# A change to a kernel

A Trainium2 kernel in Tile for eight cores. Each change is traced through the code before it is run; then its result is given, and at the end why.

## The inputs

From the reference program:

~~~python
kernel_name = 'mk_xattn_ffn_d1_seqx_r8_02c0a2'
~~~

The reference program's inputs, by name, type and shape, before any split over the cores:

~~~text
x: bfloat16 [4, 256, 128]
ctx_512: bfloat16 [4, 64, 64]
L0_xattn_Wk: bfloat16 [128, 128]
L0_xattn_bk: bfloat16 [128]
L0_xattn_Wq: bfloat16 [128, 128]
L0_xattn_bq: bfloat16 [128]
L0_xattn_Wv: bfloat16 [128, 128]
L0_xattn_bv: bfloat16 [128]
L0_xattn_Wck: bfloat16 [64, 128]
L0_xattn_bck: bfloat16 [128]
L0_xattn_Wcq: bfloat16 [128, 128]
L0_xattn_bcq: bfloat16 [128]
L0_xattn_Wcv: bfloat16 [64, 128]
L0_xattn_bcv: bfloat16 [128]
L0_xattn_Wp: bfloat16 [128, 128]
L0_xattn_bp: bfloat16 [128]
L0_ffn_Wr: bfloat16 [128, 32]
L0_ffn_br: bfloat16 [32]
L0_ffn_Wg_s: bfloat16 [128, 64]
L0_ffn_bg_s: bfloat16 [64]
L0_ffn_Wu_s: bfloat16 [128, 64]
L0_ffn_bu_s: bfloat16 [64]
L0_ffn_Wd_s: bfloat16 [64, 128]
L0_ffn_bd_s: bfloat16 [128]
L0_ffn_Wg: bfloat16 [32, 128, 64]
L0_ffn_bg: bfloat16 [32, 64]
L0_ffn_Wu: bfloat16 [32, 128, 64]
L0_ffn_bu: bfloat16 [32, 64]
L0_ffn_Wd: bfloat16 [32, 64, 128]
L0_ffn_bd: bfloat16 [32, 128]
~~~

## The kernel

This version passes the check below.

~~~python
import ml_dtypes
import numpy as np
from concourse import bass, mybir
from concourse.libnrt import PhysicalAddress, get_dma_mask_from_physical
from concourse.replica_groups import logical_to_physical_core_id
ACT = mybir.ActivationFunctionType
ALU = mybir.AluOpType
AX = mybir.AxisListType
BF = mybir.dt.bfloat16
F32 = mybir.dt.float32
NE = 8
EPS = 1e-5
P_ = "L0_xattn_"
F_ = "L0_ffn_"
def input_shard_spec():
    batch = ("core_a", "core_b")
    return {"x": (batch, None, None), "ctx_512": (batch, None, None)}
def parity_table():
    t = np.zeros((8, 128, 320), np.float32)
    for r in range(8):
        a = r % 2
        t[r, :, 0:128] = np.eye(128) * (1 - a)
        t[r, :, 128:256] = np.eye(128) * a
        pp, q = np.arange(64)[:, None], np.arange(64)[None, :]
        t[r, 0:64, 256:320] = pp <= q
        t[r, 64:128, 256:320] = pp <= q - (1 - a)
    return t.astype(ml_dtypes.bfloat16)
def static_table():
    t = np.zeros((128, 132), np.float32)
    t[:, 0:128] = np.eye(128)
    for hh in range(4):
        t[:, 128 + hh] = (np.arange(128) % 32) // 8 == hh
    return t.astype(ml_dtypes.bfloat16)
def chunk_table():
    t = np.zeros((128, 2, 4, 128), np.float32)
    for c in range(4):
        for z in range(2):
            for kk in range(4):
                t[32 * (2 * (c % 2) + z) + 16 * z + 4 * c + kk, c // 2, kk, :] = 1
    return t.reshape(128, 1024).astype(ml_dtypes.bfloat16)
def kernel(tc, ins, outs):
    nc = tc.nc
    PE, V, A, G, SP = nc.tensor, nc.vector, nc.scalar, nc.gpsimd, nc.sync
    out = outs[0]
    ptab = nc.inline_tensor(parity_table(), name="ptab")
    stab = nc.inline_tensor(static_table(), name="stab")
    ctab = nc.inline_tensor(chunk_table(), name="ctab")
    X, F = (lambda n: ins[P_ + n]), (lambda n: ins[F_ + n])
    with (
        tc.sbuf_pool(name="w", bufs=1) as wp,
        tc.psum_pool(name="ps", bufs=1) as ps,
        tc.manual_schedule(),
    ):
        def sb(shape, name, dt=BF):
            return wp.tile(shape, dt, name=name)
        def pt(bank, shape, name, dt=F32):
            return ps.tile(shape, dt, name=name, offset=2048 * bank)
        def load(eng, src, shape, name):
            t = sb(shape, name)
            eng.dma_start(out=t[:], in_=src)
            return t
        def mm(o, l, r, start=True, stop=True, **kw):
            return PE.matmul(o, lhsT=l, rhs=r, start=start, stop=stop, **kw)
        def acc(o, l, r, start=False):
            mm(o, l, r, start, True, skip_group_check=True)
        ones = sb([128, 128], "ones")
        V.memset(ones[:], 1.0)
        ctx = sb([128, 128], "ctx")
        V.memset(ctx[:], 0.0)
        rows = sb([128, 1312], "rows")
        V.memset(rows[:, 0:512], 0.0)
        V.memset(rows[:, 512:1312], 0.0)
        wc2 = sb([128, 2, 128], "wc2")
        V.memset(wc2[64:128], 0.0)
        wgu = sb([128, 2, 128], "wgu")
        V.memset(wgu[:, :, 64:128], 0.0)
        wds = sb([128, 128], "wds")
        V.memset(wds[64:128], 0.0)
        x_sb = load(SP, ins["x"][0].rearrange("(p a) c -> p a c", a=2), [128, 2, 128], "x_sb")
        A.preload_act_table_set("abs_reciprocal_sqrt_and_small")
        pid = A.partition_id()
        ct = load(A, ptab[bass.ds(pid, 1), :, :].rearrange("o p f -> p (o f)"), [128, 320], "ct")
        wcq = load(A, X("Wcq")[:, :], [128, 128], "wcq")
        SP.dma_start(out=ctx[0:64, 0:64], in_=ins["ctx_512"][0])
        st = load(SP, stab[:, :], [128, 132], "st")
        wq = load(SP, X("Wq")[:, :], [128, 128], "wq")
        wk = load(SP, X("Wk")[:, :], [128, 128], "wk")
        SP.dma_start(out=wc2[0:64, 0, :], in_=X("Wck")[:, :])
        wv = load(SP, X("Wv")[:, :], [128, 128], "wv")
        SP.dma_start(out=wc2[0:64, 1, :], in_=X("Wcv")[:, :])
        wpj = load(SP, X("Wp")[:, :], [128, 128], "wpj")
        R = {}
        off = 0
        for n, k in [(P_ + "bq", 128), (P_ + "bk", 128), (P_ + "bcq", 128), (P_ + "bck", 128),
                     (P_ + "bv", 128), (P_ + "bcv", 128), (P_ + "bp", 128),
                     (F_ + "bg_s", 128), (F_ + "bu_s", 128), (F_ + "bd_s", 128), (F_ + "br", 32)]:
            R[n] = rows[:, off : off + k]
            off += k
        def load_row(n):
            k = ins[n].shape[0]
            G.dma_start(out=R[n][0:1, 0:k], in_=ins[n].rearrange("(o n) -> o n", o=1))
        for n in ("bq", "bk", "bcq", "bck", "bv", "bcv", "bp"):
            load_row(P_ + n)
        bgu = sb([128, 2, 16], "bgu")
        for z, n in enumerate(("bg", "bu")):
            SP.dma_start(out=bgu[:, z, :], in_=F(n).rearrange("e i -> (e i)").rearrange("(p k) -> p k", k=16))
        for n in ("br", "bg_s", "bu_s", "bd_s"):
            load_row(F_ + n)
        bd4 = sb([128, 128], "bd4")
        G.dma_start(out=bd4[:], in_=F("bd")[:, :].unsqueeze(1).to_broadcast([32, 4, 128]))
        s2 = load(SP, ctab[:, :], [128, 1024], "s2")
        wg = sb([128, 32, 64], "wg")
        wu = sb([128, 32, 64], "wu")
        for t, n in ((wg, "Wg"), (wu, "Wu")):
            for e in range(0, 32, 16):
                SP.dma_start(out=t[:, e : e + 16, :], in_=F(n)[e : e + 16].rearrange("e c i -> c e i"))
        wr = load(SP, F("Wr")[:, :], [128, 32], "wr")
        SP.dma_start(out=wgu[:, 0, 0:64], in_=F("Wg_s")[:, :])
        SP.dma_start(out=wgu[:, 1, 0:64], in_=F("Wu_s")[:, :])
        SP.dma_start(out=wds[0:64, :], in_=F("Wd_s")[:, :])
        wd = load(SP, F("Wd").rearrange("e i c -> (e i) c").rearrange("(p k) c -> p k c", k=16), [128, 16, 128], "wd")
        every = sb([128, 8, 128], "every")
        G.memset(every[:], 0.0)
        G.tensor_scalar(bd4[:], bd4[:], 0.25, None, op0=ALU.mult)
        ident = st[:, 0:128]
        hm = st[:, 128:132]
        S0, S1 = ct[:, 0:128], ct[:, 128:256]
        mask = ct[:, 256:320]
        epst = sb([128, 1], "epst", F32)
        V.memset(epst[:], EPS)
        P = sb([128, 16, 4, 64], "P")
        Pc = sb([128, 16, 64], "Pc")
        va = sb([128, 2, 16, 9], "va")
        vca = sb([128, 8, 2, 9], "vca")
        V.memset(va[:, :, :, 8:9], 1.0)
        V.memset(vca[:], 0.0)
        V.memset(vca[0:64, :, 0, 8:9], 1.0)
        V.memset(vca[64:128, :, 1, 8:9], 1.0)
        st6 = sb([128, 2, 6], "st6", F32)
        mv = sb([128, 2, 2], "mv", F32)
        for a in range(2):
            V.bn_stats(st6[:, a, :], x_sb[:, a, :])
        for a in range(2):
            V.bn_aggr(mv[:, a, :], st6[:, a, :])
        rstd = sb([128, 2], "rstd", F32)
        A.activation(rstd[:], mv[:, :, 1], ACT.Abs_reciprocal_sqrt, bias=epst[:])
        A.preload_act_table_set("exp_and_others")
        xn = sb([128, 2, 128], "xn")
        for a in range(2):
            V.tensor_scalar(xn[:, a, :], x_sb[:, a, :], mv[:, a, 0:1], rstd[:, a : a + 1], op0=ALU.subtract, op1=ALU.mult)
        def warm(t, n, k, fresh=False):
            for i in range(n):
                acc(t[:, 512 - k : 512], ones[:], ones[:, 0:1].to_broadcast([128, k]), fresh and i == 0)
        w0 = pt(3, [128, 512], "w0")
        warm(w0, 7, 512, True)
        ctp = pt(5, [128, 128], "ctp", BF)
        PE.transpose(ctp[:], ctx[:], ident)
        ctxT = sb([128, 2, 64], "ctxT")
        A.copy(ctxT[:], ctp[:, 0:64].unsqueeze(1).to_broadcast([128, 2, 64]))
        hmf = sb([128, 1], "hmf", F32)
        V.tensor_copy(hmf[:], hm[:, 3:4])
        qp = pt(0, [128, 128], "qp")
        qp2 = pt(2, [128, 128], "qp2")
        kp = [pt(1, [128, 2, 64], "kp0"), pt(4, [128, 2, 64], "kp1")]
        mm(qp[:], R[P_ + "bq"], ones[:], True, False)
        mm(qp2[:], R[P_ + "bq"], ones[:], True, False)
        for j in range(2):
            acc(kp[j][:].rearrange("p a b -> p (a b)"), R[P_ + "bk"], ones[:], True)
        xop = pt(6, [128, 128], "xop")
        xhp = pt(7, [128, 128], "xhp")
        mm(xop[:], xn[:, 0, :], S0, True, False)
        mm(xop[:], xn[:, 1, :], S1, False, True)
        mm(xhp[:], xn[:, 0, :], S1, True, False)
        mm(xhp[:], xn[:, 1, :], S0, False, True)
        xo = sb([128, 128], "xo")
        xh = sb([128, 128], "xh")
        V.tensor_copy(xo[:], xop[:])
        A.copy(xh[:], xhp[:])
        mm(qp[:], wq[:], xo[:], False, True)
        mm(qp2[:], wq[:], xo[:], False, True)
        qcp = pt(6, [128, 128], "qcp")
        for j in range(2):
            acc(kp[j][:, 0, :], wk[:], xo[:, 64 * j : 64 * j + 64])
            acc(kp[j][:, 1, :], wk[:], xh[:, 64 * j : 64 * j + 64])
        mm(qcp[:], R[P_ + "bcq"], ones[:], True, False)
        mm(qcp[:], wcq[:], xo[:], False, True)
        kcp = pt(7, [128, 64], "kcp")
        mm(kcp[:], R[P_ + "bck"], ones[:, 0:64], True, False)
        mm(kcp[:], wc2[:, 0, :], ctxT[:, 0, :], False, True)
        qbd = sb([128, 4, 128], "qbd")
        V.tensor_tensor(qbd[:, 0:3], qp[:].unsqueeze(1).to_broadcast([128, 3, 128]),
                        hm[:, 0:3].unsqueeze(2).to_broadcast([128, 3, 128]), op=ALU.mult)
        A.activation(qbd[:, 3, :], qp2[:], ACT.Copy, scale=hmf[:])
        kT = sb([128, 256], "kT")
        A.copy(kT[:, 0:128], kp[0][:].rearrange("p a b -> p (a b)"))
        V.tensor_copy(kT[:, 128:256], kp[1][:].rearrange("p a b -> p (a b)"))
        qcT = sb([128, 128], "qcT")
        A.copy(qcT[:], qcp[:])
        kcbd = sb([128, 4, 64], "kcbd")
        V.tensor_tensor(kcbd[:], kcp[:].unsqueeze(1).to_broadcast([128, 4, 64]),
                        hm.unsqueeze(2).to_broadcast([128, 4, 64]), op=ALU.mult)
        xall = sb([128, 2, 2, 64], "xall")
        V.tensor_copy(xall[:, :, 0, :], xo[:].rearrange("p (j q) -> p j q", j=2))
        V.tensor_copy(xall[:, :, 1, :], xh[:].rearrange("p (j q) -> p j q", j=2))
        bT = sb([128, 128], "bT")
        V.memset(P[:, :, 2, :], 0.0)
        scale = float(np.float32(1.0 / np.sqrt(8)))
        def rows_of(g):
            return slice(32 * g, 32 * g + 32)
        def banks(tiles, g):
            return tiles[g // 2][:, 512 * (g % 2) : 512 * (g % 2) + 512].rearrange("p (h s q) -> p h s q", h=4, s=2)
        def scores_b(half):
            for g in (2 * half, 2 * half + 1):
                mm(banks(sB, g)[:, :, 0, :], kT[rows_of(g), 0:128], qbd[rows_of(g), :, 64:128])
            for j in range(2):
                for g in (2 * half, 2 * half + 1):
                    mm(banks(sB, g)[:, 2 * j : 2 * j + 2, 1, :],
                       kcbd[rows_of(g), 2 * j : 2 * j + 2, :].rearrange("p a b -> p (a b)"), qcT[rows_of(g), :])
        sA = [pt(2, [128, 1024], "sA0"), pt(4, [128, 1024], "sA1")]
        for g in range(4):
            mm(banks(sA, g)[:, :, 0, :], kT[rows_of(g), 0:128], qbd[rows_of(g), :, 0:64])
        for g in range(4):
            mm(banks(sA, g)[:, :, 1, :], kT[rows_of(g), 128:256], qbd[rows_of(g), :, 64:128])
        sB = [pt(0, [128, 1024], "sB0"), pt(2, [128, 1024], "sB1")]
        scores_b(0)
        vp = pt(6, [128, 512], "vp")
        for j in range(2):
            v = vp[:, 128 * j : 128 * j + 128]
            acc(v, ones[:], R[P_ + "bv"], j == 0)
            acc(v, xall[:, j, :, :].rearrange("p a b -> p (a b)"), wv[:])
        warm(vp, 4, 256)
        vcp = pt(7, [128, 128], "vcp")
        mm(vcp[:], ones[:], R[P_ + "bcv"], True, False)
        mm(vcp[:], ctxT[:].rearrange("p a b -> p (a b)"), wc2[:, 1, :], False, True)
        for half in range(2):
            A.activation(P[:, 8 * half : 8 * half + 8, 0:4:3, :],
                         sA[half][:].rearrange("p (h s q) -> p h s q", h=8, s=2), ACT.Exp, scale=scale)
        def mask_mul(half):
            pv = P[:, 8 * half : 8 * half + 8, 0:4:3, :]
            V.tensor_tensor(pv, pv, mask.unsqueeze(1).unsqueeze(1).to_broadcast([128, 8, 2, 64]), op=ALU.mult)
        mask_mul(0)
        V.tensor_copy(va[:, :, :, 0:8], vp[:, 0:256].rearrange("p (j h d) -> p j h d", j=2, h=16))
        for half in range(2):
            pr = slice(64 * half, 64 * half + 64)
            V.tensor_copy(vca[pr, :, half, 0:8], vcp[pr, :].rearrange("p (j two d) -> p j two d", j=8, two=2)[:, :, half, :])
        bg4 = sb([128, 4, 32], "bg4")
        V.tensor_copy(bg4[:], bgu[:].rearrange("p z k -> p (z k)").unsqueeze(1).to_broadcast([128, 4, 32]))
        mask_mul(1)
        scores_b(1)
        for half in range(2):
            sv = sB[half][:].rearrange("p (h s q) -> p h s q", h=8, s=2)
            hs = slice(8 * half, 8 * half + 8)
            A.activation(P[:, hs, 1, :], sv[:, :, 0, :], ACT.Exp, scale=scale)
            A.activation(Pc[:, hs, :], sv[:, :, 1, :], ACT.Exp, scale=scale)
        fin = sb([128, 128], "fin")
        def sums_in_range(rec):
            t1 = sb([128, 32], "t1")
            t2 = sb([128, 32], "t2")
            cnt = sb([128, 1], "cnt", F32)
            junk = sb([128, 32], "junk", F32)
            r = rec[:].rearrange("p a b -> p (a b)")
            V.tensor_scalar(t1[:], r, 1e-30, None, op0=ALU.is_ge)
            V.scalar_tensor_tensor(t2[:], r, 1e25, t1[:], op0=ALU.is_le, op1=ALU.mult)
            cp = pt(0, [128, 32], "cp")
            mm(cp[:], ones[:], t2[:])
            A.activation(junk[:], cp[:], ACT.Copy, accum_out=cnt[:])
            return cnt
        def attend_and_finish(checked):
            ysf = pt(6, [128, 16, 9], "ysf")
            ycr = pt(5, [128, 16, 9], "ycr")
            x1p = pt(7, [128, 512], "x1p")
            def pv_second(half):
                for h in range(8 * half, 8 * half + 8):
                    acc(ysf[:, h, :], P[:, h, 2:4, :].rearrange("p a b -> p (a b)"), va[:, 1, h, :], h == 0)
            def pv_first(half):
                for h in range(8 * half, 8 * half + 8):
                    acc(ysf[:, h, :], P[:, h, 0:2, :].rearrange("p a b -> p (a b)"), va[:, 0, h, :])
            def pv_cross(half):
                for pr in range(4 * half, 4 * half + 4):
                    acc(ycr[:, 2 * pr : 2 * pr + 2, :].rearrange("p a b -> p (a b)"),
                        Pc[:, 2 * pr : 2 * pr + 2, :].rearrange("p a b -> p (a b)"),
                        vca[:, pr, :, :].rearrange("p a b -> p (a b)"), pr == 0)
            pv_second(0)
            pv_first(0)
            acc(x1p[:, 0:128], S0, x_sb[:, 0, :], True)
            acc(x1p[:, 0:128], S1, x_sb[:, 1, :])
            acc(x1p[:, 0:128], ones[:], R[P_ + "bp"])
            if checked:
                btp = pt(4, [128, 128], "btp")
                mm(btp[:], bg4[:].rearrange("p a b -> p (a b)"), ident)
                V.tensor_copy(bT[:], btp[:])
            warm(x1p, 2, 256)
            pv_cross(0)
            pv_second(1)
            warm(x1p, 2, 256)
            pv_first(1)
            warm(x1p, 2, 256)
            pv_cross(1)
            rec = sb([128, 2, 16], "rec", F32)
            yn = sb([128, 2, 16, 8], "yn")
            for z, y in enumerate((ysf, ycr)):
                V.reciprocal(rec[:, z, :], y[:, :, 8])
                V.tensor_tensor(yn[:, z], y[:, :, 0:8], rec[:, z, :].unsqueeze(2).to_broadcast([128, 16, 8]), op=ALU.mult)
            cnt = unsafe = None
            gp, up = {}, {}
            def bias(cs):
                for c in cs:
                    gp[c] = pt((4, 2, 0, 4)[c], [128, 512], "g%d" % c)
                    up[c] = pt((5, 3, 1, 5)[c], [128, 512], "u%d" % c)
                    for z, t in enumerate((gp[c], up[c])):
                        r = 2 * (c % 2) + z
                        acc(t[:], bT[32 * r : 32 * r + 32, :], s2[32 * r : 32 * r + 32, 512 * (c // 2) : 512 * (c // 2) + 512], True)
            bias((1,))
            ytp = pt(6, [128, 128], "ytp")
            mm(ytp[:], yn[:, 0].rearrange("p a b -> p (a b)"), ident, True, False)
            bias((0,))
            mm(ytp[:], yn[:, 1].rearrange("p a b -> p (a b)"), ident, False, True)
            if checked:
                cnt = sums_in_range(rec)
            warm(x1p, 1, 256)
            yT = sb([128, 128], "yT")
            V.tensor_copy(yT[:], ytp[:])
            acc(x1p[:, 0:128], yT[:], wpj[:])
            bias((2,))
            s6 = sb([128, 6], "s6", F32)
            mv2 = sb([128, 2], "mv2", F32)
            V.bn_stats(s6[:], x1p[:, 0:128])
            V.bn_aggr(mv2[:], s6[:])
            rs2 = sb([128, 1], "rs2", F32)
            A.activation(rs2[:], mv2[:, 1:2], ACT.Abs_reciprocal_sqrt, bias=epst[:])
            A.preload_act_table_set("silu_and_others")
            x1c = sb([128, 128], "x1c")
            V.tensor_scalar(x1c[:], x1p[:, 0:128], mv2[:, 0:1], None, op0=ALU.subtract)
            dg = sb([128, 128], "dg")
            V.tensor_scalar(dg[:], ident, rs2[:], None, op0=ALU.mult)
            xt2 = pt(6, [128, 512], "xt2")
            warm(xt2, 6, 256, True)
            mm(xt2[:, 0:128], x1c[:], dg[:])
            xT = sb([128, 128], "xT")
            V.tensor_copy(xT[:], xt2[:, 0:128])
            wgf = wg[:].rearrange("p e i -> p (e i)").rearrange("p (q k) -> p k q", k=16)
            wuf = wu[:].rearrange("p e i -> p (e i)").rearrange("p (q k) -> p k q", k=16)
            sil = sb([128, 16, 128], "sil")
            su = sb([128, 16, 128], "su")
            act = sb([128, 16, 128], "act")
            def fl(z, c):
                return z[:, 4 * c : 4 * c + 4, :].rearrange("p a b -> p (a b)")
            def gate(c):
                for kk in range(4):
                    acc(gp[c][:, 128 * kk : 128 * kk + 128], wgf[:, 4 * c + kk, :], xT[:])
            def upp(c):
                for kk in range(4):
                    acc(up[c][:, 128 * kk : 128 * kk + 128], wuf[:, 4 * c + kk, :], xT[:])
            def silu(c):
                A.activation(fl(sil, c), gp[c][:], ACT.Silu)
            def su_mul(c):
                V.tensor_tensor(fl(su, c), fl(sil, c), up[c][:], op=ALU.mult)
            lg = x1p[:, 128:160]
            acc(lg, ones[:], R[F_ + "br"])
            acc(lg, xT[:], wr[:])
            lg2 = pt(6, [128, 32], "lg2")
            acc(lg2[:], ones[:], R[F_ + "br"], True)
            acc(lg2[:], xT[:], wr[:])
            top = sb([128, 8], "top", F32)
            V.max(top[:], lg)
            rest = sb([128, 32], "rest", F32)
            V.match_replace(rest[:], top[:], lg, -3.0e38)
            sel = sb([128, 32], "sel", F32)
            V.tensor_scalar(sel[:], rest[:], -1.0e38, None, op0=ALU.is_le)
            th = sb([128, 32], "th", F32)
            A.activation(th[:], lg2[:], ACT.Tanh, scale=0.5)
            wun = sb([128, 32, 4], "wun")
            ssum = sb([128, 1], "ssum", F32)
            V.scalar_tensor_tensor(wun[:], th[:].unsqueeze(2).to_broadcast([128, 32, 4]), 1.0,
                                   sel[:].unsqueeze(2).to_broadcast([128, 32, 4]), op0=ALU.add, op1=ALU.mult)
            uc = sb([128, 16, 128], "uc")
            def copy_up(c):
                A.copy(fl(uc, c), up[c][:])
            def su_fast(c):
                V.tensor_tensor(fl(su, c), fl(sil, c), fl(uc, c), op=ALU.mult)
            def w_mul(c):
                V.tensor_tensor(act[:, 4 * c : 4 * c + 4, :], su[:, 4 * c : 4 * c + 4, :],
                                wbc[:].unsqueeze(1).to_broadcast([128, 4, 128]), op=ALU.mult)
            gate(0)
            silu(0)
            upp(0)
            gate(1)
            silu(1)
            upp(1)
            copy_up(1)
            gate(2)
            wtp = pt(6, [128, 128], "wtp", BF)
            PE.transpose(wtp[:], wun[:].rearrange("p a b -> p (a b)"), ident)
            upp(2)
            silu(2)
            copy_up(2)
            su_mul(0)
            wbc = sb([128, 128], "wbc")
            V.tensor_copy(wbc[:], wtp[:])
            bias((3,))
            gate(3)
            silu(3)
            upp(3)
            shp = pt(6, [128, 256], "shp")
            acc(shp[:, 0:128], R[F_ + "bg_s"], ones[:], True)
            acc(shp[:, 128:256], R[F_ + "bu_s"], ones[:])
            acc(shp[:, 0:128], wgu[:, 0, :], xT[:])
            acc(shp[:, 128:256], wgu[:, 1, :], xT[:])
            ssil = sb([128, 128], "ssil")
            A.activation(ssil[:], shp[:, 0:128], ACT.Silu)
            sjunk = sb([128, 32], "sjunk", F32)
            A.activation(sjunk[:], wun[:, :, 0], ACT.Copy, accum_out=ssum[:])
            (G if checked else V).tensor_scalar(ssum[:], ssum[:], 2e-9, None, op0=ALU.add)
            w_mul(0)
            su_fast(1)
            w_mul(1)
            if checked:
                unsafe = nc.values_load(
                    cnt[0:1, :].bitcast(mybir.dt.int32),
                    engines=[mybir.EngineType.PE, mybir.EngineType.Activation, mybir.EngineType.DVE],
                    skip_runtime_bounds_check_because="only compared, never an address")
            su_fast(2)
            su_mul(3)
            w_mul(2)
            sact = sb([128, 128], "sact")
            V.tensor_tensor(sact[:], ssil[:], shp[:, 128:256], op=ALU.mult)
            w_mul(3)
            rinv = sb([128, 1], "rinv", F32)
            V.reciprocal(rinv[:], ssum[:])
            rp = pt(2, [128, 128], "rp")
            acc(rp[:], wbc[:], bd4[:], True)
            def down(c):
                for k in range(4 * c, 4 * c + 4):
                    acc(rp[:], act[:, k, :], wd[:, k, :])
            acc(x1p[:, 0:128], ones[:], R[F_ + "bd_s"])
            down(0)
            down(1)
            down(2)
            acc(x1p[:, 0:128], sact[:], wds[:])
            base = sb([128, 128], "base", F32)
            A.copy(base[:], x1p[:, 0:128])
            down(3)
            V.scalar_tensor_tensor(fin[:], rp[:], rinv[:], base[:], op0=ALU.mult, op1=ALU.add)
            return unsafe
        unsafe = attend_and_finish(True)
        with tc.If(unsafe != 0x45800000):
            mdup = sb([128, 2, 64], "mdup")
            V.tensor_copy(mdup[:], mask.unsqueeze(1).to_broadcast([128, 2, 64]))
            mtp = pt(0, [128, 128], "mtp")
            mm(mtp[:], mdup[:].rearrange("p a b -> p (a b)"), ident)
            madd = sb([128, 2, 128], "madd", F32)
            BIG = 1e38
            V.memset(madd[0:64, 1, :], -BIG)
            V.memset(madd[64:128, 0, :], 0.0)
            V.tensor_scalar(madd[0:64, 0, :], mtp[0:64], -1.0, BIG, op0=ALU.add, op1=ALU.mult)
            V.tensor_scalar(madd[64:128, 1, :], mtp[64:128], -1.0, BIG, op0=ALU.add, op1=ALU.mult)
            sm = sb([128, 4, 320], "sm", F32)
            mx = sb([128, 2, 4], "mx", F32)
            pb = sb([128, 4, 256], "pb")
            pcb = sb([128, 4, 64], "pcb")
            A.preload_act_table_set("exp_and_others")
            for g in range(4):
                r = rows_of(g)
                sp = pt(0, [128, 4, 256], "sp")
                sc = pt(2, [128, 4, 64], "sc")
                for hh in range(4):
                    mm(sp[:, hh, :], qbd[r, hh, :], kT[r, :])
                mm(sc[:].rearrange("p a b -> p (a b)"), qcT[r, :], kcbd[r].rearrange("p a b -> p (a b)"))
                V.tensor_tensor(sm[:, :, 0:256], sp[:],
                                madd[:].rearrange("p a b -> p (a b)").unsqueeze(1).to_broadcast([128, 4, 256]), op=ALU.add)
                V.reduce_max(mx[:, 0, :], sm[:, :, 0:256], axis=AX.X)
                V.reduce_max(mx[:, 1, :], sc[:], axis=AX.X)
                V.tensor_tensor(sm[:, :, 0:256], sm[:, :, 0:256],
                                mx[:, 0, :].unsqueeze(2).to_broadcast([128, 4, 256]), op=ALU.subtract)
                V.tensor_tensor(sm[:, :, 256:320], sc[:], mx[:, 1, :].unsqueeze(2).to_broadcast([128, 4, 64]), op=ALU.subtract)
                A.activation(pb[:], sm[:, :, 0:256], ACT.Exp, scale=scale)
                A.activation(pcb[:], sm[:, :, 256:320], ACT.Exp, scale=scale)
                tp = pt(3, [128, 4, 2, 128], "tp", BF)
                tcr = pt(4, [128, 4, 64], "tcr", BF)
                for hh in range(4):
                    for j in range(2):
                        PE.transpose(tp[:, hh, j, :], pb[:, hh, 128 * j : 128 * j + 128], ident)
                for j in range(2):
                    PE.transpose(tcr[:, 2 * j : 2 * j + 2, :].rearrange("p a b -> p (a b)"),
                                 pcb[:, 2 * j : 2 * j + 2, :].rearrange("p a b -> p (a b)"), ident)
                hs = slice(4 * g, 4 * g + 4)
                V.tensor_copy(P[:, hs, 0:2, :].rearrange("p h a b -> p h (a b)"), tp[:, :, 0, :])
                V.tensor_copy(P[:, hs, 3, :], tp[:, :, 1, 64:128])
                V.tensor_copy(Pc[:, hs, :], tcr[:])
            attend_and_finish(False)
        with tc.collective(replica_groups=[list(range(8))], shared_outs=[every[:]], sems=1) as cc:
            (recv,) = cc.sems
            for arm in tc.SwitchCoreId([mybir.EngineType.Pool]):
                me = arm.logical % 8
                root = logical_to_physical_core_id(arm.logical - me, arm.node_id_4)
                pa = PhysicalAddress.from_phys(root, node_id=arm.node_id_4)
                full = get_dma_mask_from_physical(arm.pa.phys, root)
                bits = [b for b in range(16) if full >> b & 1]
                cc.remote_dma(every[:, me, :], fin[:], remote_sem=recv, pid=pa.pnc, routing_id=pa.rid,
                              dma_engine_mask=sum(1 << b for b in bits[:NE]))
                if me == 0:
                    cc.wait_inc(recv, 8 * NE, acquire=[every[:]])
        SP.dma_start(out=out.rearrange("b (p a) c -> p b (a c)", a=2),
                     in_=every[:].rearrange("p (b a) c -> p b (a c)", a=2))
~~~

## The check

Each version is built for the chip and then run in the instruction-level simulator with its race detector on. The run must end, and the outputs must be finite and agree with the reference within bounds. A version can fail by a data race, a semaphore race, a deadlock, NaN or inf, wrong values, a read of memory that it has not written, or a refusal by the build. The simulator fills memory that was never written with NaN and refuses most reads of bytes that still belong to an earlier tile. Tile gives a tile its slot at its first write; tiles of one tag take their slots in the order in which the code first writes them, while other ready work may be reordered; a deadlock over slots is found when the kernel is built.

## Change 1, to the kernel above

~~~diff
--- before.py
+++ after.py
@@ -152,7 +152,7 @@
             for i in range(n):
                 acc(t[:, 512 - k : 512], ones[:], ones[:, 0:1].to_broadcast([128, k]), fresh and i == 0)
         w0 = pt(3, [128, 512], "w0")
-        warm(w0, 7, 512, True)
+        warm(w0, 6, 512, True)
         ctp = pt(5, [128, 128], "ctp", BF)
         PE.transpose(ctp[:], ctx[:], ident)
         ctxT = sb([128, 2, 64], "ctxT")
@@ -252,6 +252,7 @@
             hs = slice(8 * half, 8 * half + 8)
             A.activation(P[:, hs, 1, :], sv[:, :, 0, :], ACT.Exp, scale=scale)
             A.activation(Pc[:, hs, :], sv[:, :, 1, :], ACT.Exp, scale=scale)
+        A.preload_act_table_set("abs_reciprocal_sqrt_and_small")
         fin = sb([128, 128], "fin")
         def sums_in_range(rec):
             t1 = sb([128, 32], "t1")
@@ -289,12 +290,11 @@
                 btp = pt(4, [128, 128], "btp")
                 mm(btp[:], bg4[:].rearrange("p a b -> p (a b)"), ident)
                 V.tensor_copy(bT[:], btp[:])
+            pv_cross(0)
             warm(x1p, 2, 256)
-            pv_cross(0)
             pv_second(1)
-            warm(x1p, 2, 256)
             pv_first(1)
-            warm(x1p, 2, 256)
+            warm(x1p, 1, 256)
             pv_cross(1)
             rec = sb([128, 2, 16], "rec", F32)
             yn = sb([128, 2, 16, 8], "yn")
@@ -310,10 +310,11 @@
                     for z, t in enumerate((gp[c], up[c])):
                         r = 2 * (c % 2) + z
                         acc(t[:], bT[32 * r : 32 * r + 32, :], s2[32 * r : 32 * r + 32, 512 * (c // 2) : 512 * (c // 2) + 512], True)
-            bias((1,))
+            bias((2,))
+            warm(x1p, 1, 256)
             ytp = pt(6, [128, 128], "ytp")
             mm(ytp[:], yn[:, 0].rearrange("p a b -> p (a b)"), ident, True, False)
-            bias((0,))
+            warm(x1p, 1, 256)
             mm(ytp[:], yn[:, 1].rearrange("p a b -> p (a b)"), ident, False, True)
             if checked:
                 cnt = sums_in_range(rec)
@@ -321,7 +322,7 @@
             yT = sb([128, 128], "yT")
             V.tensor_copy(yT[:], ytp[:])
             acc(x1p[:, 0:128], yT[:], wpj[:])
-            bias((2,))
+            bias((0, 1))
             s6 = sb([128, 6], "s6", F32)
             mv2 = sb([128, 2], "mv2", F32)
             V.bn_stats(s6[:], x1p[:, 0:128])
@@ -378,8 +379,8 @@
                 A.copy(fl(uc, c), up[c][:])
             def su_fast(c):
                 V.tensor_tensor(fl(su, c), fl(sil, c), fl(uc, c), op=ALU.mult)
-            def w_mul(c):
-                V.tensor_tensor(act[:, 4 * c : 4 * c + 4, :], su[:, 4 * c : 4 * c + 4, :],
+            def w_mul(c, eng=V):
+                eng.tensor_tensor(act[:, 4 * c : 4 * c + 4, :], su[:, 4 * c : 4 * c + 4, :],
                                 wbc[:].unsqueeze(1).to_broadcast([128, 4, 128]), op=ALU.mult)
             gate(0)
             silu(0)
@@ -411,7 +412,7 @@
             sjunk = sb([128, 32], "sjunk", F32)
             A.activation(sjunk[:], wun[:, :, 0], ACT.Copy, accum_out=ssum[:])
             (G if checked else V).tensor_scalar(ssum[:], ssum[:], 2e-9, None, op0=ALU.add)
-            w_mul(0)
+            w_mul(0, G if checked else V)
             su_fast(1)
             w_mul(1)
             if checked:
~~~

### Trace

1. The diff, in order.
   - `warm(w0, 6, 512, True)`: one fewer filler matmul, bank 3.
   - An added `A.preload_act_table_set("abs_reciprocal_sqrt_and_small")` after the score exponentials.
   - `pv_cross(0)` (bank 5) moves before a warm, one warm is dropped and one is shortened (x1p, bank 7, columns 256:512).
   - `bias((1,))` becomes `bias((2,))` plus a warm; `bias((0,))` becomes a warm; the later `bias((2,))` becomes `bias((0, 1))`. The bias calls touch banks 0 to 5.
   - `w_mul` takes an engine, and `w_mul(0, G if checked else V)` puts a product over `act`, `su` and `wbc` on GpSimd.

2. Does w0 still have a start? `fresh and i == 0` gives True for i=0 and False for i=1..5. The values in w0 are never read, so six trips instead of seven change no result. Closed.

3. Does the new table preload break a function on the scalar queue? After it come the `ACT.Copy` in `sums_in_range` with `accum_out`, then `Abs_reciprocal_sqrt` into `rs2`. The Trainium skill's ScalarE page says that cheap functions such as copy appear in every set. The next preload, `silu_and_others`, still precedes Silu and Tanh as before, and the fallback block has its own `exp_and_others` preload. Closed.

4. Do the x1p warms disturb the residual? `acc(x1p[:, 0:128], S0, x_sb[:, 0, :], True)` is the first matmul into x1p and clears the bits of bank 7. Every warm call uses start False and columns 512-256=256 up to 512, so columns 0:128 and 128:160 are not named. The first warm write to 256:512 overwrites on clear bits, and later ones add finite numbers that nobody reads. Closed by the column ranges.

5. Does moving `pv_cross(0)` matter? It writes ycr in bank 5 with `pr == 0` as start, for pairs 0..3, and `pv_cross(1)` continues with pairs 4..7. Pc and vca were written before the function. The start comes first in that bank in either order. Closed.

6. Is GpSimd legal for `w_mul(0)`? `act`, `su` and `wbc` are all SBUF tiles in bf16, and none is PSUM. `su_mul(0)` writes su rows 0..3 and `V.tensor_copy(wbc[:], wtp[:])` writes wbc, both earlier in the code and tracked across engines by Tile. `down(0)` reads act[:, 0:4], and Tile adds the wait from GpSimd to PE. On GpSimd the preceding `ssum` add touches other bytes. Closed.

7. Now the bias order. Banks come from `(4, 2, 0, 4)[c]` and `(5, 3, 1, 5)[c]`:
   - c=0: banks 4 and 5
   - c=1: banks 2 and 3
   - c=2: banks 0 and 1
   - c=3: banks 4 and 5

   Before the change, c=1 came first, then c=0, then `cnt = sums_in_range(rec)`, and only afterwards c=2.

8. For the new late call `bias((0, 1))`: g0 takes bank 4, where btp was already copied to bT. u0 takes bank 5, where ycr was last read by the `yn` product. g1 and u1 take banks 2 and 3, where sB1 was last read by the second pair of exponentials. All those readers precede it in the code. Their matmuls read bT and s2, written earlier. `gate(0)` and `gate(1)` come later. Closed for c=0 and c=1.

9. For the new early call `bias((2,))`: g2 is `pt(0, [128, 512])`, which is 2048 bytes, the whole of bank 0; u2 is bank 1. The previous tenant is sB0 (banks 0 and 1), whose readers are the half-0 exponentials. The first write is therefore possible: r = 2*(2%2)+z gives 0 and 1, s2 columns 512:1024. Up to here nothing fails.

10. Which tile takes bank 0 next? With `checked` True, `sums_in_range(rec)` follows the second `ytp` matmul and contains `cp = pt(0, [128, 32], "cp")` and `mm(cp[:], ones[:], t2[:])`. This is offset 0, bytes 0..127 of bank 0, inside g2. Is g2 finished by then? No: `gate(2)` has four `acc(gp[2]...)` matmuls, and `silu(2)` reads `gp[c][:]`. Both stand far later in the code.

11. What does cp's first write wait for? A tile gets its slot at first write, and the previous tenant's release depends on all its accessors. For g2 the accessors are the bias matmul, the four matmuls of `gate(2)`, and `silu(2)` on the scalar engine. So the cp matmul waits for `silu(2)`.

12. Can `silu(2)` run before the cp matmul? `gate(2)` is on the tensor queue behind cp's matmul, since the code is under `tc.manual_schedule()` and matmuls start and complete in program order by the Trainium skill's TensorE page. Trip by trip: bias 2, ytp, cp (blocked on g2's release), then `wpj`, bias 0 and 1, xt2, gate 0, gate 1, gate 2. `gate(2)` also needs xT, which depends on the `wpj` matmul behind cp. The cycle is cp → release of g2 → `silu(2)` → `gate(2)` → behind cp. It closes in the first, checked call on every schedule.

13. If overlapping offsets were ordered only by bytes, would it still be right? cp's `mm` has start True, so it clears the written bits of bank 0 in all four quadrants. `gate(2)` with start False would then overwrite columns 32:512, losing the bias, and add counts near 32 into columns 0:32. That is wrong values in chunk 2 of the experts, so this reading does not pass either.

14. The unchecked call has no cp; there g2 in bank 0 follows mtp and sp, both already read. The fault lies only in the checked call, which is always built.

15. Weighing: the table load, the warms and the GpSimd product all close. Bank 0 now has cp written between g2's bias and g2's use. By slot rules this is a certain circular wait, found at build and so met first; wrong values would be the second reading, and a refused read of overwritten tile bytes the third. The forecast is a deadlock over bank 0.

Verdict before the run: it deadlocks (chance of passing: 3 in 100).

### Result

The version deadlocked.

~~~text
concourse.bass_interp.DeadlockException: Deadlock detected!
Tile cp_375 (needed by I-376, InstMatmult from kernel.py::63) is waiting for a slot of tag 'offset=0 bytes=2048 bufs=1 align_bytes=32' of pool 'ps' (bufs=1); all of that tag's slots are held by g2_360.
If the tiles on a line above must be live at the same time, raise bufs= for their tag or give some of them another tag.
If tiles on the same bytes must be live at the same time, give one of them other bytes, for example with offset= or a larger ring window.
Core 0, ins I-377, InstActivation from kernel.py::267 deadlocked waiting for instruction I-376, InstMatmult from kernel.py::63 to complete in instruction I-377
Core 0, ins I-378, InstMatmult from kernel.py::63 deadlocked waiting for instruction I-376, InstMatmult from kernel.py::63 to start in instruction I-378
Core 0, ins I-381, InstMatmult from kernel.py::63 deadlocked waiting for instruction I-378, InstMatmult from kernel.py::63 to start in instruction I-381
Core 0, ins I-392, InstBNStats from kernel.py::328 deadlocked waiting for instruction I-381, InstMatmult from kernel.py::63 to complete in instruction I-392
Core 0, ins I-392, InstBNStats from kernel.py::328 deadlocked waiting for instruction I-378, InstMatmult from kernel.py::63 to complete in instruction I-392
Core 0, ins I-393, InstBNStatsAggregate from kernel.py::329 deadlocked waiting for instruction I-392, InstBNStats from kernels/tile
~~~

## Trying a fix

Steps 9 to 12 found this fault: I-376 is the count matmul needing cp_375, and g2_360 is the holder of bank 0, taken early by `bias((2,))`. The count needs an idle bank; bank 2 is free from sB1's last read until `bias((0, 1))`.

~~~diff
--- before.py
+++ after.py
@@ -263,5 +263,5 @@
             V.tensor_scalar(t1[:], r, 1e-30, None, op0=ALU.is_ge)
             V.scalar_tensor_tensor(t2[:], r, 1e25, t1[:], op0=ALU.is_le, op1=ALU.mult)
-            cp = pt(0, [128, 32], "cp")
+            cp = pt(2, [128, 32], "cp")
             mm(cp[:], ones[:], t2[:])
             A.activation(junk[:], cp[:], ACT.Copy, accum_out=cnt[:])
~~~

In bank 2, cp waits only for sB1, whose exponentials stand earlier. Its reader, the `ACT.Copy` into `junk`, needs nothing behind it on the tensor queue, so g1's later bias can follow. Bank 0 then stays with g2 through `silu(2)`. No extra PSUM is used. The remaining risk is a second fault hidden behind the build stop, in the GpSimd product or the added table load; both look sound, so the risk is small. Chance of passing: 92 in 100.

The patched version passed the check.

The run confirms that the cycle over bank 0 is gone, with every other line of the change kept; the patched version was not run on a chip. The patch cures the fault. With it, g1's bias in bank 2 also waits for the copy into `junk`. Bank 4 is another place, free from the copy of btp into bT until g0's bias. No run tested the change's other hunks alone.

## Why change 1 failed

The rule that decides the case is that tiles of `ps` with one offset and one slot size (here offset=0, bytes=2048) share one slot, and a new tile's first write waits for the last use of the tile holding it. It comes from the message and from the fixed offsets in the code. Before the change, cp was written ahead of `bias((2,))`, after sB0 had been read, and the scalar copy into `junk` released bank 0 for g2.

On a chip. The build stops while the instructions are being ordered, so no program exists and nothing reaches a chip.

The trace in hindsight. The forecast was right, and its cause is the reported one. Steps 9 to 12 decided it and hold.

One number in step 13 is false: the counts are not near 32. `mm(cp[:], ones[:], t2[:])` sums `t2` over 128 partitions, so each count is 128 when all sums are in range, and 32 of them give the 4096 that `0x45800000` encodes as a float. The verdict does not rest on it.

Step 13's wrong-values reading was only a hypothetical and was not run. In the patched version cp is in bank 2, so it cannot arise there. That version leaves the preload, the warms and the GpSimd product unchanged, so its run shows that together they pass the check, as steps 2 to 6 expected.

To carry over. When a fixed-offset PSUM tile's first write is moved earlier, list every other tile first written at that bank between the moved write and the moved tile's last use. Check that this last use neither depends on one of those first writes nor is, or depends on, an instruction queued behind it.
